# A change to a kernel

A Trainium2 kernel in raw Bass. Each change is traced through the code before it is run; then its result is given, and at the end why.

## The inputs

From the reference program:

~~~python
kernel_name = 'mk_xattn_ffn_d4_seqx_r4_4443a2'
~~~

The reference program's inputs, by name, type and shape:

~~~text
x: float32 [4, 512, 512]
ctx_512: float32 [4, 512, 128]
L0_xattn_W_k: float32 [128, 128]
L0_xattn_b_k: float32 [128]
L0_xattn_ln_gamma: float32 [512]
L0_xattn_ln_beta: float32 [512]
L0_ffn_w_gate_up: float32 [4096, 512]
L0_ffn_w_proj: float32 [512, 2048]
L1_xattn_Wq: float32 [512, 512]
L1_xattn_Wkv_expand: float32 [1024, 128]
L1_xattn_Wout: float32 [512, 512]
L1_ffn_Wg: float32 [512, 4]
L1_ffn_bg: float32 [4]
L1_ffn_W1: float32 [4, 512, 2048]
L1_ffn_W2: float32 [4, 2048, 512]
L2_ffn_router_weight: float32 [8, 512]
L2_ffn_gate_up_proj: float32 [8, 704, 512]
L2_ffn_down_proj: float32 [8, 512, 352]
L2_ffn_sh_gate_w: float32 [1408, 512]
L2_ffn_sh_up_w: float32 [1408, 512]
L2_ffn_sh_down_w: float32 [512, 1408]
L2_ffn_shared_gate_w: float32 [1, 512]
L3_ffn_wg: float32 [512, 8]
L3_ffn_w1: float32 [8, 256, 512]
L3_ffn_w2: float32 [8, 512, 256]
~~~

## The kernel

This version passes the check below. Parts that the changes do not touch are left out, as marked.

~~~python
from contextlib import ExitStack, contextmanager
import numpy as np
import concourse.bass as bass
from concourse import mybir
ALU = mybir.AluOpType
ACT = mybir.ActivationFunctionType
AX = mybir.AxisListType
F32 = mybir.dt.float32
F32R = mybir.dt.float32r
BF16 = mybir.dt.bfloat16
I32 = mybir.dt.int32
P = 128
B, S, D = 4, 512, 512
DC = D // P
TB = S // P
NT = B * TB
# ... lines 17 to 48 left out
class Room:
    def __init__(self, memory, block, psum):
        self.memory, self.block, self.psum = memory, block, psum
        self.banks = [psum[:, 512 * n:512 * (n + 1)] for n in range(8)]
    def tiles(self, n):
        return self.banks[n].rearrange("p (c q) -> p c q", q=P)
@contextmanager
def stage_room(k, joined=None):
# ... lines 57 to 60 left out
    with ExitStack() as memory:
        psum = k.ps(memory, f"psum{k.rooms}", [P, 8 * 512])
        with k.nc.Block() as block:
            yield Room(memory, block, psum)
# ... lines 65 to 71 left out
def stage_load(k, zeros):
    nc = k.nc
    with ExitStack() as ctx:
# ... lines 75 to 78 left out
        def _(sp):
            for b in range(B):
                tiles = slice(b * TB, (b + 1) * TB)
                sp.dma_start(k.x[:, tiles, :], x_rows[:, tiles, :]).then_inc(x_landed, DMA)
# ... lines 83 to 93 left out
class Quantizer:
# ... lines 95 to 97 left out
    def __init__(self, k, ctx, means, w_in, w_out, width):
# ... lines 99 to 102 left out
        self.scale, self.result, self.quant = pair("scale", BF16), pair("result", BF16), pair("quant", BF16)
# ... lines 104 to 115 left out
    def take_apart(self, act, c, s, landings):
# ... lines 117 to 121 left out
        act.activation(self.limit[s][:, :], self.mag[s][:, :], ACT.Copy, scale=1.0 / self.OVER_HALF).then_inc(self.split, 1)
    def take_means(self, act, c, s):
        act.wait_ge(self.summed, c + 1)
        act.wait_ge(self.done, c + 1)
        act.activation(self.scale[s][:, :], self.means[:, :], ACT.Copy).then_inc(self.scaled, 1)
# ... lines 127 to 132 left out
    def quantize(self, dve, c, s):
        mag, scale, step = self.mag[s][:, :], self.scale[s][:, :], self.step
        dve.wait_ge(self.scaled, c + 2)
        dve.scalar_tensor_tensor(out=self.over[:, :], in0=scale, scalar=self.LEAST, in1=self.limit[s][:, :],
                                 op0=ALU.max, op1=ALU.is_lt).then_inc(step, 1)
        dve.wait_ge(step, 3 * c + 1)
        dve.scalar_tensor_tensor(out=self.what[:, :], in0=scale, scalar=self.LEAST, in1=self.over[:, :],
# ... lines 140 to 166 left out
def stage_norm(k, nm, xT=None, tokens=None, rows=None, joined=None, beside=None, before=None, bank=0, woven=None):
    with stage_room(k, joined) as room:
# ... lines 169 to 175 left out
        if xT is not None:
            normed = [k.sb(ctx, f"{nm}_normed{u}", [P, D]) for u in range(TB)]
            turned_ps = [room.tiles(bank + u) for u in range(TB)]
# ... lines 179 to 253 left out
        def _(act):
# ... lines 255 to 259 left out
            def apply(b, s):
                for u in range(TB):
# ... lines 262 to 272 left out
                    act.activation(dst, xt, ACT.Identity, bias=shift[s][:, u:u + 1], scale=rstd[s][:, u:u + 1]).then_inc(ready, 1)
# ... lines 274 to 298 left out
        def _(pe):
            def turn(b):
# ... lines 301 to 307 left out
            if woven is not None:
                woven.pe(pe, turn, low, TB)
                return
            with pe.Fori(0, B) as b:
                turn(b)
    return (low, TB + NT), normed, [(sem, COPIES) for sem in copied]
def stage_ffn(k, nm, xT, stream, func, gated, units, unit_rows, unroll, weights_by_block=False, exact=False,
              scale=None, rms=False, store=None, beside=None, joined=None, xT_made=None,
# ... lines 316 to 324 left out
    with stage_room(k, joined) as room:
# ... lines 326 to 340 left out
        out = room.banks[0:TB]
        hid_ps = [room.banks[TB + 2 * h:TB + 2 * h + 2] for h in range(G)]
# ... lines 343 to 353 left out
        def load(sp, landed, dst, free, first, last, q, slot, index):
# ... lines 355 to 357 left out
            sp.dma_start(to, dram_row(stream, index)[:, first:last]).then_inc(landed[slot], DMA)
# ... lines 359 to 369 left out
        def split_hi(act, landed, product, raw, hi, made, q, slot, landings, first=False):
            act.wait_ge(landed[slot], DMA * landings)
            if not first:
                act.wait_ge(product, q + 1)
            act.activation(hi[slot][:, :], raw[slot][:, :], ACT.Copy).then_inc(made, 1)
        def split_lo(dve, landed, product, raw, hi, lo, hi_made, made, q, slot, landings, first=False):
            dve.wait_ge(landed[slot], DMA * landings)
            dve.wait_ge(hi_made, CR + q + 1)
            if not first:
# ... lines 379 to 441 left out
        def _(pe):
# ... lines 443 to 465 left out
            def output(b, odd, earlier, it, r, first, last):
# ... lines 467 to 473 left out
                for t in range(TB):
                    if first:
# ... lines 476 to 478 left out
                    pe.matmul(out[t][:, :], hid_hi[s][0:n, tok], w2_hi[s][0:n, :], start=first, stop=False)
# ... lines 480 to 485 left out
            def body(b, odd, earlier, it, opening):
                for r in range(unroll):
# ... lines 488 to 493 left out
                    elif not opening:
# ... lines 495 to 533 left out
        def _(dve):
            def take(b, unit, done):
                dve.wait_ge(out_product, CR + done)
                for t in range(TB):
# ... lines 538 to 542 left out
                    factor = inv[:, t:t + 1] if rms else scale(b * TB + t, unit)
                    dve.scalar_tensor_tensor(out=xt, in0=out[t][:, :], scalar=factor, in1=xt,
# ... lines 545 to 551 left out
            def body(b, odd, earlier, it, opening):
                for r in range(unroll):
# ... lines 554 to 565 left out
                    if rms:
                        first = opening and r == 0
                        dst = sumsq if first else square
                        dve.wait_ge(ssq, b + 1)
                        dve.tensor_tensor(dst[:, :], hid[s][:, :], hid[s][:, :], ALU.mult).then_inc(squared, 1)
                        if not first:
# ... lines 572 to 601 left out
def stage_xattn0(k, xT, w_in, w_out, room, xT_made, probs):
# ... lines 603 to 614 left out
    shared_ps = room.banks[4]
    kvT_ps, outT_ps, kv_ps = shared_ps, shared_ps, room.tiles(4)
    sim = room.banks[0:TB]
# ... lines 618 to 623 left out
    quantizer = Quantizer(k, ctx, room.psum[:, 5 * S:8 * S], w_in, w_out, w_out.shape[2])
# ... lines 625 to 670 left out
    def _(act):
# ... lines 672 to 682 left out
        with act.Fori(0, B) as b:
# ... lines 684 to 694 left out
            for t in range(TB):
                act.wait_ge(max_made, TB * b + t + 1)
                act.wait_ge(x_made, TB * b + t + 1)
                act.activation(probs[t][:, :], logits[:, t, :], ACT.Exp, bias=minus_max[:, t:t + 1],
# ... lines 699 to 703 left out
    def _(dve):
# ... lines 705 to 711 left out
        with dve.Fori(0, B) as b:
# ... lines 713 to 726 left out
            for t in range(TB):
# ... lines 728 to 731 left out
                dve.tensor_reduce(minus_max[:, t:t + 1], logits[:, t, :], AX.X, ALU.max, negate=True).then_inc(max_made, 1)
# ... lines 733 to 735 left out
            for t in range(TB):
# ... lines 737 to 740 left out
                dve.scalar_tensor_tensor(out=xt, in0=probs[t][:, :], scalar=inv[:, t:t + 1], in1=xt,
# ... lines 742 to 758 left out
def stage_causal_inputs(k, nm, weights_q, weights_kv, ctxT, q_parts, k_parts, c_parts, values):
    with stage_room(k) as room:
# ... lines 761 to 771 left out
        q_ps, kv_ps = room.banks[4:6], room.banks[6:8]
# ... lines 773 to 829 left out
        class Woven:
            def pe(pe, turn, x_made, x_before):
# ... lines 832 to 862 left out
                turn(0)
                turn(1)
                pe.wait_ge(wq_hi, 1)
                pe.wait_ge(wq_lo, 1)
                for b in range(B):
# ... lines 868 to 871 left out
                    if b + 2 < B:
                        turn(b + 2)
# ... lines 874 to 963 left out
def stage_attend_causal(k, nm, q_parts, k_parts, values, tops, y_g, factor):
    HD, H, PARTS = HEAD1, 2, 3
    USED = PARTS * HD
    PAIRS = H * TB
    RING, SLOTS, LEAD, AHEAD = PAIRS, 8, 3, 6
    OW = P // H
    ROUND = GROUPS // B
    ROUNDS = (GROUPS - 1 - AHEAD) // ROUND
    LOADS, PUTS = 2 * PARTS, H
    FIRST, LAST, MOVE, RES = (5, 7), (0, 2), 2, 5
    MASKED = -1e30
    TURNS = 3
    with stage_room(k) as room:
# ... lines 977 to 979 left out
        qT = [sb(f"qT{r}", [P, H, S], F32R) for r in range(SLOTS)]
        kT = [sb(f"kT{r}", [P, H, S], F32R) for r in range(SLOTS)]
        vals = [sb(f"vals{r}", [P, TB, H, OW]) for r in range(SLOTS)]
        probs = [sb(f"probs{n}", [P, S]) for n in range(RING)]
        resT = sb("resT", [P, S])
        maxima, inv = sb("maxima", [P, H, TB]), sb("inv", [P, TB, H])
        split = sb("split", [P, 2 * H, 2, TB], F32R)
        across = [sb(f"across{r}", [P, 4 * H * TB]) for r in range(2)]
        gap = sb("gap", [P, PAIRS])
        ident16, mask = sb("ident16", [P, P], BF16), sb("mask", [P, P], BF16)
        score, scoreT, res = room.banks[0:4], room.banks[4:4 + TURNS], room.banks[7]
        turn = room.tiles(4 + (RES + 1) % TURNS)
        landed, put, v_landed = ([k.sems(ctx, nm, f"{n}{r}")[0] for r in range(SLOTS)] for n in ("landed", "put", "v_landed"))
        (keys_cleared, cleared, consts, scored, maxed, max_split, max_turned, max_out, scoredT, exped, selected, valued, res_moved, turned_res,
         inv_made, finished) = k.sems(
            ctx, nm, "keys_cleared cleared consts scored maxed max_split max_turned max_out scoredT exped selected valued res_moved turned_res "
            "inv_made finished")
        def all_slots(engine, slot):
# ... lines 998 to 1001 left out
            for s in range(ROUND * ROUNDS + 1, GROUPS):
                slot(s, s - ROUND * ROUNDS, ROUNDS, GROUPS - 1 - s)
        def is_first(s):
            return isinstance(s, int) and s == 0
        def use(place, j):
# ... lines 1007 to 1011 left out
        def turn_of(n):
            return (n if n <= RES else n + 1) % TURNS
        @block.vector
        def _(dve):
            for r in range(SLOTS):
                dve.memset(kT[r][USED:USED + 2, :, :].bitcast(F32), -1.0).then_inc(keys_cleared, 1)
# ... lines 1018 to 1029 left out
        def _(sp):
            def load(place, j):
                b, n = batch_piece(place, j)
                r, tokens = place % SLOTS, bass.ds(b * S, S)
                for tile, (hi, lo), order in ((qT[r], q_parts, (0, 1, 0)), (kT[r], k_parts, (0, 0, 1))):
# ... lines 1035 to 1044 left out
            def put_max(place, g):
# ... lines 1046 to 1048 left out
                for h in range(H):
                    dst = qT[r][USED:USED + 2, h, :].bitcast(F32).rearrange("o (t b i) -> o t b i", t=TB, b=TB)
                    sp.dma_start(dst, rows[h]).then_inc(put[r], DMA)
            for g in range(LEAD):
# ... lines 1053 to 1056 left out
            load(LEAD, 0)
# ... lines 1058 to 1060 left out
            for g in range(LEAD + 1, AHEAD):
# ... lines 1062 to 1074 left out
        def _(pe):
            pe.sem_inc(valued, RING)
            def scores(g, place, j, n):
                t, h = tile_head(n)
                r, width = place % SLOTS, P * (t + 1)
                if n == 0:
                    pe.wait_ge(landed[r], LOADS * DMA * (use(place, j) + 1))
                pe.wait_ge(maxed, PAIRS * g + n + 1)
                pe.matmul(score[n % 4][:, 0:width], qT[r][0:USED, h, t * P:(t + 1) * P], kT[r][0:USED, h, 0:width], start=True, stop=True)
                pe.matmul(score[n % 4][:, t * P:width], ident16[:, :], mask[:, :], start=False, stop=True,
                          skip_group_check=True).then_inc(scored, 1)
            def scores_T(g, place, j, n):
                t, h, r = n // H, n % H, place % SLOTS
                if n == 0:
                    pe.wait_ge(put[r], PUTS * DMA * (use(place, j) + 1))
                if n == 0 and not is_first(g):
                    pe.wait_ge(finished, g)
                elif n > 0:
                    pe.wait_ge(exped, PAIRS * g + (n if n <= RES else n + 1))
                pe.matmul(scoreT[turn_of(n)][:, 0:S - t * P], kT[r][0:USED + 2, h, t * P:(t + 1) * P], qT[r][0:USED + 2, h, t * P:S],
                          start=True, stop=True).then_inc(scoredT, 1)
            def results(g, place, j, t):
                if t == 0:
                    pe.wait_ge(v_landed[place % SLOTS], DMA * (use(place, j) + 1))
                    if not is_first(g):
                        pe.wait_ge(res_moved, g)
                for h in range(H):
                    n = t * H + h
                    pe.wait_ge(selected, PAIRS * g + n + 1)
                    pe.matmul(res[h * OW:(h + 1) * OW, t * P:S], vals[place % SLOTS][:, t, h, :], probs[n][:, 0:S - t * P],
                              start=(t == 0), stop=(t == TB - 1), tile_position=(0, h * OW), skip_group_check=True).then_inc(valued, 1)
            def turn_results():
                for t in range(TB):
                    mm = pe.transpose(turn[:, t, :], resT[:, t * P:(t + 1) * P], k.ident[:, :])
                mm.then_inc(turned_res, 1)
            pe.wait_ge(consts, CONSTS)
            for g in range(LEAD):
                for n in range(PAIRS):
                    scores(g, g, 0, n)
            pe.wait_ge(keys_cleared, SLOTS)
            def slot(s, place, j, ahead):
                first = is_first(s)
                for n in range(PAIRS):
                    scores_T(s, place, j, n)
                    if ahead >= LEAD:
                        scores(s + LEAD, place + LEAD, j, n)
                    if n in LAST and not first:
# ... lines 1122 to 1124 left out
                    if n == RES and not first:
                        pe.wait_ge(res_moved, s)
                        pe.wait_ge(exped, PAIRS * s + RES + 1)
                        turn_results()
            all_slots(pe, slot)
            results(GROUPS - 1, GROUPS - 1 - ROUND * ROUNDS, ROUNDS, 2)
            results(GROUPS - 1, GROUPS - 1 - ROUND * ROUNDS, ROUNDS, 3)
            pe.wait_ge(res_moved, GROUPS)
            pe.wait_ge(finished, GROUPS)
            turn_results()
        @block.scalar
        def _(act):
            act.sem_inc(exped, 2)
            def move_res(g):
                act.wait_ge(valued, RING + PAIRS * (g + 1))
                if not is_first(g):
                    act.wait_ge(turned_res, g)
                act.activation(resT[:, :], res[:, :], ACT.Copy).then_inc(res_moved, 1)
            def slot(s, place, j, ahead):
                for n in range(PAIRS):
                    width = S - n // H * P
                    act.wait_ge(scoredT, PAIRS * s + n + 1)
                    act.wait_ge(valued, PAIRS * s + n + 1)
                    act.activation(probs[n][:, 0:width], scoreT[turn_of(n)][:, 0:width], ACT.Exp, scale=factor).then_inc(exped, 1)
                    if n == MOVE and not is_first(s):
                        move_res(s - 1)
            all_slots(act, slot)
            move_res(GROUPS - 1)
        @block.gpsimd
        def _(pool):
            def slot(s, place, j, ahead):
                for n in range(PAIRS):
                    pool.wait_ge(exped, 2 + PAIRS * s + n + 1)
                    pool.tensor_tensor(gap[:, n:n + 1], k.ones[:, 0:1], k.ones[:, 0:1], ALU.mult)
                    pool.affine_select(out=probs[n][:, 0:P], in_=probs[n][:, 0:P], compare_op=ALU.is_ge, fill=0.0, base=0,
                                       pattern=[[1, P]], channel_multiplier=-1).then_inc(selected, 1)
            all_slots(pool, slot)
        @block.vector
        def _(dve):
            dve.sem_inc(maxed, 4)
            dve.sem_inc(finished, 1)
            dve.wait_ge(consts, CONSTS)
            def maximum(g, n):
                t, h = tile_head(n)
                dve.wait_ge(scored, PAIRS * g + n + 1)
                dve.tensor_reduce(maxima[:, h, t:t + 1], score[n % 4][:, 0:P * (t + 1)], AX.X, ALU.max).then_inc(maxed, 1)
            def split_maxima(g, place):
                hi, lo = split[:, 0:H, 0, :], split[:, 0:H, 1, :]
                dve.wait_ge(maxed, 4 + PAIRS * (g + 1))
                if not (isinstance(g, int) and g < 1):
                    dve.wait_ge(max_turned, g)
                dve.tensor_copy(hi, maxima[:, :, :]).then_inc(max_split, 1)
                dve.wait_ge(max_split, 2 * g + 1)
                dve.tensor_tensor(lo, maxima[:, :, :], hi.bitcast(F32), ALU.subtract).then_inc(max_split, 1)
                dve.wait_ge(max_split, 2 * g + 2)
                if not (isinstance(g, int) and g < 2):
                    dve.wait_ge(max_out, DMA * (g - 1))
                dve.transpose(across[place % 2][:, :], split[:, :, :, :].rearrange("p h o t -> p (h o t)").bitcast(F32)).then_inc(max_turned, 1)
            def finish(g):
                dve.wait_ge(turned_res, g + 1)
                r = turn[:, :, :].rearrange("p t (h o) -> p t h o", h=H)
                dve.reciprocal(inv[:, :, :], r[:, :, :, HD]).then_inc(inv_made, 1)
                dve.wait_ge(inv_made, g + 1)
                dst = y_g[:, bass.ds(g, 1), :, :].rearrange("p o t (h d) -> p (o t) h d", h=H)
                dve.tensor_tensor(dst, r[:, :, :, 0:HD], inv[:, :, :].rearrange("p t (h o) -> p t h o", o=1).to_broadcast([P, TB, H, HD]),
                                  ALU.mult).then_inc(finished, 1)
            for g in range(LEAD):
                for n in range(PAIRS):
                    maximum(g, n)
                if g < 2:
                    split_maxima(g, g)
            def slot(s, place, j, ahead):
                if ahead >= 2:
                    split_maxima(s + 2, place + 2)
                for n in range(PAIRS):
                    if ahead >= LEAD:
                        maximum(s + LEAD, n)
                    if n == RES and not is_first(s):
                        finish(s - 1)
            all_slots(dve, slot)
            finish(GROUPS - 1)
def stage_attend_shared(k, nm, ctx_g, q_hi, q_lo, k_hi, k_lo, tops, factor, queries):
    HD, H, PARTS = HEAD2, 4, 3
# ... lines 1208 to 1221 stand in the diff
            return k.sb(ctx, f"{nm}_{name}", shape, dt)
        xT = [sb(f"xT_{part}", [P, DC, N], F32R) for part in ("hi", "lo")]
        qT = [sb(f"qT{r}", [P, 2, S], F32R) for r in range(SLOTS)]
        kT = [sb(f"kT{r}", [P, S], F32R) for r in range(SLOTS)]
        vals = [sb(f"vals{r}", [P, TB, OW]) for r in range(2)]
        probs = [sb(f"probs{n}", [P, S]) for n in range(RING)]
        resT = sb("resT", [P, S])
        maxima, inv = [sb(f"maxima{r}", [P, H, TB]) for r in range(2)], sb("inv", [P, TB, H])
# ... lines 1230 to 1237 stand in the diff
            ctx, nm, "cleared consts spilled scored maxed max_split max_turned max_out scoredT exped valued vals_kept res_moved turned_res "
            "inv_made finished added")
        def head_tile(n):
# ... lines 1241 to 1250 stand in the diff
                dve.memset(kT[r][:, :].bitcast(F32), -1.0).then_inc(cleared, 1)
            for r in range(2):
                dve.memset(vals[r][:, :, :], 0.0).then_inc(consts, 1)
            dve.wait_ge(consts, 2)
            for r in range(2):
                dve.memset(vals[r][:, :, HD:HD + 1], 1.0).then_inc(consts, 1)
        made, before = queries(room, xT)
        @block.sync
        def _(sp):
            def spill(b):
                sp.wait_ge(made, before + TB * (b + 1))
                part = slice(b * S, (b + 1) * S)
                for dst, src in zip((q_hi, q_lo), xT):
                    sp.dma_start(dst.rearrange("(c p) t -> p c t", p=P)[:, :, part], src[:, :, part].bitcast(F32)).then_inc(spilled, DMA)
            def load(g):
                b, n = g // PER, g % PER
                r, tokens = g % SLOTS, slice(b * S, (b + 1) * S)
                if n == 0:
                    sp.wait_ge(spilled, 2 * DMA * (b + 1))
                for par in range(2):
                    for i, src in enumerate((q_hi, q_lo, q_hi)):
                        at = HALF * par + HD * i
                        rows = src[n * H * HD:(n + 1) * H * HD, tokens].rearrange("(jj par d) t -> par d jj t", jj=2, par=2)
                        sp.dma_start(qT[r][at:at + HD, :, :].bitcast(F32), rows[par]).then_inc(landed[r], DMA)
                    for i, src in enumerate((k_hi, k_hi, k_lo)):
                        at = HALF * par + HD * i
                        sp.dma_start(kT[r][at:at + HD, :].bitcast(F32), src[n * HD:(n + 1) * HD, tokens]).then_inc(landed[r], DMA)
            def send_max(g):
                sp.wait_ge(max_turned, g + 1)
                sp.dma_start(tops[g % 4, :, :], across[g % 2][:, :]).then_inc(max_out, DMA)
            def put_max(g):
                r = g % SLOTS
                sp.wait_ge(max_out, DMA * (g + 1))
                rows = tops[g % 4, :, :].rearrange("(b h o t) i -> h o t b i", b=TB, h=H, o=2)
                for jj in range(2):
                    for par in range(2):
                        at = HALF * par + USED
                        dst = qT[r][at:at + 2, jj, :].bitcast(F32).rearrange("o (t b i) -> o t b i", t=TB, b=TB)
                        sp.dma_start(dst, rows[2 * jj + 1 - par]).then_inc(put[r], DMA)
            sp.wait_ge(cleared, SLOTS)
            spill(0)
            for g in range(3):
                load(g)
            for g in range(PUT):
                send_max(g)
                put_max(g)
                if 3 + g < AHEAD:
                    load(3 + g)
            for g in range(3 + PUT, AHEAD):
                load(g)
            spill(1)
            for s in range(GROUPS):
                if s + PUT < GROUPS:
                    send_max(s + PUT)
                    put_max(s + PUT)
                if s + AHEAD < GROUPS:
                    load(s + AHEAD)
                if s % PER == 0 and s // PER + 2 < B:
                    spill(s // PER + 2)
        @block.tensor
        def _(pe):
            pe.sem_inc(valued, RING)
            pe.sem_inc(turned_res, 1)
            def scores(g, n):
                jj, par, t = head_tile(n)
# ... lines 1316 to 1338 stand in the diff
                    pe.wait_ge(vals_kept, g + 1)
                    if g > 0:
# ... lines 1341 to 1350 stand in the diff
            pe.wait_ge(consts, 4)
            for g in range(LEAD):
                for n in range(PAIRS):
                    scores(g, n)
            pe.wait_ge(made, before + N // P)
            for s in range(GROUPS):
                for n in range(PAIRS):
                    scores_T(s, n)
                    if s + LEAD < GROUPS:
                        scores(s + LEAD, n)
                    if n == LAST and s > 0:
                        results(s - 1, TB - 1)
                    if n in VALUES:
# ... lines 1364 to 1377 stand in the diff
                act.activation(resT[:, :], res[:, :], ACT.Copy).then_inc(res_moved, 1)
            for s in range(GROUPS):
# ... lines 1380 to 1402 stand in the diff
                    dve.wait_ge(max_out, DMA * (g - 1))
# ... lines 1404 to 1409 stand in the diff
                dve.wait_ge(added, g + 1)
# ... lines 1411 to 1434 stand in the diff
                pool.wait_ge(max_split, 2 * g + 1)
                pool.tensor_tensor(lo, top, hi.bitcast(F32), ALU.subtract).then_inc(max_split, 1)
            def keep_values(g):
                if g > 1:
                    pool.wait_ge(valued, RING + PAIRS * (g - 1))
                pool.tensor_copy(vals[g % 2][:, :, 0:HD], ctx_g[:, g, :, :]).then_inc(vals_kept, 1)
            def add(g):
                b, n = g // PER, g % PER
                pool.wait_ge(finished, g + 2)
                xt = k.x[:, b * TB:(b + 1) * TB, n * H * HD:(n + 1) * H * HD]
                pool.tensor_tensor(xt, xt, result[:, :, :], ALU.add).then_inc(added, 1)
            pool.wait_ge(consts, 4)
            keep_values(0)
            for g in range(PUT):
                split_maxima(g)
            for s in range(GROUPS):
                if s + PUT < GROUPS:
                    split_maxima(s + PUT)
                if s + 1 < GROUPS:
                    keep_values(s + 1)
                if s > 0:
                    add(s - 1)
            add(GROUPS - 1)
def stage_project(k, nm, q_g, weights, beside):
    PIECES = q_g.shape[1] // B
    with stage_room(k) as room:
        ctx, block = room.memory, room.block
        raw, w_hi, w_lo = k.sb(ctx, f"{nm}_raw", [P, DC, D]), k.sb(ctx, f"{nm}_w_hi", [P, DC, D], F32R), k.sb(ctx, f"{nm}_w_lo", [P, DC, D], F32R)
        fed = [k.sb(ctx, f"{nm}_fed{s}", [P, D]) for s in range(2)]
        hi = [k.sb(ctx, f"{nm}_hi{s}", [P, DC, P], F32R) for s in range(2)]
        lo = [k.sb(ctx, f"{nm}_lo{s}", [P, DC, P], F32R) for s in range(2)]
        gap = k.sb(ctx, f"{nm}_gap", [P, TB])
        turned_ps, out = [room.tiles(s) for s in range(2)], room.banks[2:4]
        landed, w_hi_made, w_lo_made, fed_made, turned, hi_made, lo_made, product, taken = k.sems(
            ctx, nm, "landed w_hi_made w_lo_made fed_made turned hi_made lo_made product taken")
        def place(b, t):
            return of_batch(q_g, b, t)
        @block.sync
        def _(sp):
            sp.dma_start(raw[:, :, :], weights).then_inc(landed, DMA)
            sp.wait_ge(landed, DMA)
            beside(sp)
        @block.scalar
        def _(act):
            act.wait_ge(landed, DMA)
            act.activation(w_hi[:, :, :], raw[:, :, :], ACT.Copy).then_inc(w_hi_made, 1)
        @block.vector
        def _(dve):
            dve.wait_ge(w_hi_made, 1)
            dve.tensor_tensor(w_lo[:, :, :], raw[:, :, :], w_hi[:, :, :].bitcast(F32), ALU.subtract).then_inc(w_lo_made, 1)
        @block.gpsimd
        def _(pool):
            one = k.ones[:, 0:D // PIECES].rearrange("p (o f) -> p o f", o=1).to_broadcast([P, PIECES, D // PIECES])
            with pool.Fori(0, B) as b:
                for t in range(TB):
                    pool.wait_ge(turned, TB * b + t + 1)
                    pool.tensor_tensor(gap[:, t:t + 1], k.ones[:, 0:1], k.ones[:, 0:1], ALU.mult)
                    pool.tensor_tensor(fed[t % 2][:, :].rearrange("p (n f) -> p n f", n=PIECES), place(b, t), one, ALU.mult).then_inc(fed_made, 1)
        @block.tensor
        def _(pe):
            pe.sem_inc(turned, 2)
            def turn(b, t):
                s = t % 2
                pe.wait_ge(fed_made, TB * b + t + 1)
                pe.wait_ge(lo_made, TB * b + t + 1)
                for c in range(DC):
                    mm = pe.transpose(turned_ps[s][:, c, :], fed[s][:, c * P:(c + 1) * P], k.ident[:, :])
                mm.then_inc(turned, 1)
            def multiply(b, t):
                s = t % 2
                pe.wait_ge(taken, TB * b + t + 1)
                pe.wait_ge(hi_made, TB * b + t + 1)
                pe.wait_ge(lo_made, 2 + TB * b + t + 1)
                for c in range(DC):
                    for i, (lhs, w) in enumerate(((hi, w_hi), (hi, w_lo), (lo, w_hi))):
                        mm = pe.matmul(out[s][:, :], lhs[s][:, c, :], w[:, c, :], start=(c == 0 and i == 0), stop=(c == DC - 1 and i == 2))
                mm.then_inc(product, 1)
            pe.wait_ge(w_hi_made, 1)
            pe.wait_ge(w_lo_made, 1)
            def body(b, first):
                for t in range(TB):
                    turn(b, t)
                    if t > 0:
                        multiply(b, t - 1)
                    elif not first:
# ... lines 1520 to 1533 left out
        def _(dve):
# ... lines 1535 to 1541 left out
            def body(b, first):
                for t in range(TB):
# ... lines 1544 to 1549 left out
                    elif not first:
# ... lines 1551 to 1555 left out
def stage_route(k, nm, xT, weights, experts, top, probs, choice=None, bias=None, gates=0, straight=False, joined=None,
                xT_made=None, early=None):
    E, R = experts, experts + (1 if gates else 0)
    with stage_room(k, joined) as room:
# ... lines 1560 to 1567 left out
        columns_ps, turned_ps = room.banks[0][0:R, :], room.tiles(1)
        zeroed, landed, w_hi_made, w_lo_made, product, columns_made, turned, taken, compared, step, exped = k.sems(
            ctx, nm, "zeroed landed w_hi_made w_lo_made product columns_made turned taken compared step exped")
# ... lines 1571 to 1613 left out
        def _(act):
# ... lines 1615 to 1621 left out
            act.activation(exps[:, :, :], shifted[:, :, :], ACT.Exp).then_inc(exped, 1)
            if gates:
                act.activation(probs[:, :, E:E + gates], logits[:, :, E:R].to_broadcast([P, NT, gates]), ACT.Sigmoid).then_inc(exped, 1)
                act.wait_ge(exped, 2)
        @block.vector
        def _(dve):
# ... lines 1628 to 1638 left out
            dve.tensor_reduce(top1[:, :], lg, AX.X, ALU.max).then_inc(step, 1)
# ... lines 1640 to 1651 left out
            dve.tensor_reduce(rank[:, :, :], beats[:, :, :, :].rearrange("p j t e -> p t e j"), AX.X, ALU.add).then_inc(step, 1)
# ... lines 1653 to 1655 left out
            dve.wait_ge(exped, 1)
            dve.tensor_tensor(kept[:, :, :], exps[:, :, :], chosen[:, :, :], ALU.mult).then_inc(step, 1)
            dve.wait_ge(step, n + 5)
            dve.tensor_reduce(total[:, :], kept[:, :, :], AX.X, ALU.add).then_inc(step, 1)
# ... lines 1660 to 1662 left out
            p = probs[:, :, 0:E]
# ... lines 1664 to 1670 left out
            if gates:
                dve.wait_ge(exped, 2)
def emit_picks(dve, step, n, choice, top, keeps, slot, probs, number, tiles, last, slots, homes, factors):
    picked, part, has, at, none = tiles
    for c in range(top):
        dve.scalar_tensor_tensor(out=picked, in0=choice, scalar=float(c), in1=keeps, op0=ALU.is_equal, op1=ALU.mult).then_inc(step, 1)
        dve.wait_ge(step, n + 1)
        dve.tensor_reduce(has, picked, AX.X, ALU.add).then_inc(step, 1)
        dve.tensor_tensor(part, picked, slot, ALU.mult).then_inc(step, 1)
        dve.wait_ge(step, n + 3)
        dve.tensor_reduce(at, part, AX.X, ALU.add).then_inc(step, 1)
# ... lines 1682 to 1684 left out
        dve.tensor_tensor(part, picked, probs, ALU.mult).then_inc(step, 1)
# ... lines 1686 to 1688 left out
        dve.tensor_reduce(factors[:, c, :], part, AX.X, ALU.add).then_inc(step, 1)
# ... lines 1690 to 1697 left out
def stage_capacity(k, nm, probs, choice, top, slots, homes, factors):
    nc = k.nc
    E, CAP = EXPERTS1, CAP1
    LAST = E * CAP
    WAYS, ROUNDS = 7, 10
    with ExitStack() as ctx:
        score = k.sb(ctx, f"{nm}_score", [P, E, NT])
# ... lines 1705 to 1709 left out
        best, room = k.sb(ctx, f"{nm}_best", [P, E]), k.sb(ctx, f"{nm}_room", [P, E])
        above, tied, kept, before, place, fits, ones = (k.sb(ctx, f"{nm}_{n}", [P, E, NT]) for n in (
            "above", "tied", "kept", "before", "place", "fits", "ones"))
# ... lines 1713 to 1747 left out
        def _(dve):
# ... lines 1749 to 1751 left out
            p_of, chose = (t[:, :, 0:E].rearrange("p t e -> p e t") for t in (probs, chosen))
            dve.scalar_tensor_tensor(out=score[:, :, :], in0=chose, scalar=-1.0, in1=p_of, op0=ALU.add, op1=ALU.add).then_inc(step, 1)
# ... lines 1754 to 1760 left out
            with dve.Fori(0, ROUNDS) as i:
# ... lines 1762 to 1767 left out
                dve.tensor_tensor(hits[:, :, :, :], score[:, :, :].rearrange("p e (o t) -> p e o t", o=1).to_broadcast(shape),
                                  tried.rearrange("p e (w o) -> p e w o", o=1).to_broadcast(shape), ALU.is_ge).then_inc(bit, 1)
                dve.wait_ge(bit, n + 2)
                dve.tensor_reduce(counts[:, :, :], hits[:, :, :, :], AX.X, ALU.add).then_inc(bit, 1)
# ... lines 1772 to 1776 left out
                dve.tensor_reduce(best[:, :], fitting[:, :, :], AX.X, ALU.max).then_inc(bit, 1)
# ... lines 1778 to 1781 left out
            def places(n, first):
                dve.tensor_tensor_scan(before[:, :, :].rearrange("p e t -> p (e t)"), ones[:, :, :].rearrange("p e t -> p (e t)"),
                                       sums[:, first, :, :].rearrange("p e t -> p (e t)"), 0.0, ALU.mult, ALU.add).then_inc(step, 1)
                dve.wait_ge(step, n + 1)
                dve.tensor_tensor(before[:, :, :], before[:, :, :], sums[:, first, :, :], ALU.subtract).then_inc(step, 1)
                dve.wait_ge(step, n + 2)
                dve.tensor_tensor(place[:, :, :], before[:, :, :], sums[:, first + 1, :, :], ALU.add).then_inc(step, 1)
# ... lines 1789 to 1792 left out
            dve.tensor_tensor(above[:, :, :], score[:, :, :], over_tiles(smallest), ALU.is_gt).then_inc(step, 1)
            dve.tensor_tensor(tied[:, :, :], score[:, :, :], over_tiles(smallest), ALU.is_equal).then_inc(step, 1)
            dve.wait_ge(summed, 1)
            dve.tensor_reduce(best[:, :], sums[:, 0, :, :], AX.X, ALU.add).then_inc(step, 1)
# ... lines 1797 to 1810 left out
            emit_picks(dve, step, 17 + E, choice[:, :, :], top, kept[:, :, :].rearrange("p e t -> p t e"), slot[:, :, :], probs[:, :, 0:E],
                       number[:, :], (picked[:, :, :], part[:, :, :], has[:, :], at[:, :], none[:, :]), LAST, slots, homes, factors)
def stage_spread(k, nm, probs, choice, top, slots, homes, factors, table, joined=None):
    E, C = EXPERTS2, len(HID2)
    LAST = BLOCKS2 * BLOCK2
    SHIFT = BLOCK2.bit_length() - 1
    with stage_room(k, joined) as room:
        ctx, block = room.memory, room.block
        chosen, before, place, ones, slot_e = (k.sb(ctx, f"{nm}_{n}", [P, E, NT]) for n in ("chosen", "before", "place", "ones", "slot_e"))
# ... lines 1820 to 1827 left out
        sums = room.banks[2][:, 0:2 * E * NT].rearrange("p (s e t) -> p s e t", s=2, e=E)
# ... lines 1829 to 1845 left out
        def _(dve):
# ... lines 1847 to 1883 left out
            dve.tensor_reduce(owner[:, :], begun[:, :, :], AX.X, ALU.add).then_inc(step, 1)
# ... lines 1885 to 1888 left out
            emit_picks(dve, step, picks_from, choice[:, :, :], top, chosen[:, :, :].rearrange("p e t -> p t e"),
                       slot_e[:, :, :].rearrange("p e t -> p t e"), probs[:, :, 0:E], number[:, :],
                       (picked[:, :, :], part[:, :, :], has[:, :], at[:, :], none[:, :]), LAST, slots, homes, factors)
    return step, picks_from + 10 * top
def emit_dispatch(pool, rows, slots, top, gathered, last, sent, after=()):
# ... lines 1894 to 1900 left out
def stage_turn(k, nm, rows, xT, joined, rows_made):
    U = 4
    with stage_room(k, joined) as room:
        ctx, block = room.memory, room.block
        raw = [k.sb(ctx, f"{nm}_raw{u}", [P, D]) for u in range(U)]
        turned_ps = [room.tiles(u) for u in range(U)]
        landed = k.sems(ctx, nm, " ".join(f"landed{u}" for u in range(U)))
        turned, high, low = k.sems(ctx, nm, "turned high low")
        tiles = rows.rearrange("(t p) d -> t p d", p=P)
        @block.sync
        def _(sp):
            sp.wait_ge(*rows_made)
            with sp.Fori(0, NT // U) as j:
                for u in range(U):
                    sp.wait_ge(turned, U * j + u + 1)
                    sp.dma_start(raw[u][:, :], dram_row(tiles, U * j + u)).then_inc(landed[u], DMA)
# ... lines 1917 to 1975 left out
def stage_experts(k, nm, stream, table, gathered, y, func, fetched, scratch):
# ... lines 1977 to 1979 left out
    with ExitStack() as ctx:
# ... lines 1981 to 2018 left out
        def _(pe):
            pe.sem_inc(hid_product, C)
            pe.sem_inc(out_product, C)
            def turn(b):
# ... lines 2023 to 2058 left out
            turn(0)
            with pe.Fori(0, BLOCKS2) as b:
                hidden(b, 0)
                for c in range(1, C):
                    hidden(b, c)
                    if c == C - 1:
                        turn(b + 1)
# ... lines 2066 to 2068 left out
        def _(act):
# ... lines 2070 to 2082 left out
            def take(b, first):
                act.wait_ge(out_product, C * b + 2 * C)
                if not first:
# ... lines 2086 to 2090 left out
            def body(b, last, position):
                if position > 0:
                    take(b - 1, position == 1)
                for c in range(C):
# ... lines 2095 to 2105 left out
                    elif not last:
# ... lines 2107 to 2118 left out
        def _(dve):
# ... lines 2120 to 2133 left out
            def body(b, last):
                for c in range(C):
# ... lines 2136 to 2145 left out
                    elif not last:
# ... lines 2147 to 2154 left out
def stage_store(k, out):
    with ExitStack() as ctx:
# ... lines 2157 to 2159 left out
        def _(sp):
            out_rows = out.rearrange("b (t p) d -> p (b t) d", p=P)
            for b in range(B):
                tiles = slice(b * TB, (b + 1) * TB)
                sp.dma_start(out_rows[:, tiles, :], k.x[:, tiles, :]).then_inc(stored, DMA)
            sp.wait_ge(stored, B * DMA)
GROUPS = B * 8
HEAD1, HEAD2 = 32, 16
EXPERTS3 = 8
SHARED = 2
# ... lines 2170 to 2172 left out
def build_program(nc, dram, out):
# ... lines 2174 to 2176 left out
    with ExitStack() as program:
# ... lines 2178 to 2202 left out
        with ExitStack() as ctx:
            stage_causal_inputs(k, "n2", dram["wq1"], dram["wkv1"], dram["ctxT"], (scratch["q_hi"], scratch["q_lo"]),
                                (scratch["k1_hi"], scratch["k1_lo"]), (scratch["k_hi"], scratch["k_lo"]), scratch["values1"])
            y_g = k.sb(ctx, "a1_y", [P, GROUPS, TB, 2 * HEAD1])
# ... lines 2207 to 2211 left out
        ctx_g = k.sb(program, "ctx_g", [P, GROUPS, TB, HEAD2])
# ... lines 2213 to 2217 left out
        with ExitStack() as ctx:
            slots = k.sb(ctx, "f1_slots", [P, 2, NT], I32)
            with ExitStack() as rows_ctx:
                rows = k.sb(rows_ctx, "f1_rows", [P, NT, D])
                probs, choice = (k.sb(rows_ctx, f"f1_{n}", [P, NT, EXPERTS1]) for n in ("probs", "choice"))
                with ExitStack() as xT_ctx:
                    xT = transposed(xT_ctx, "r1")
                    with stage_room(k) as room:
                        made, _, _ = stage_norm(k, "n3", xT=xT, rows=rows, joined=room)
                        stage_route(k, "rt1", xT, dram["router1"], EXPERTS1, 2, probs, choice=choice, bias=dram["bias1"], joined=room,
                                    xT_made=made, early=lambda: room.block.sync(fetch_ctx))
                stage_capacity(k, "cap1", probs, choice, 2, slots, homes1, factors1)
                xT = transposed(rows_ctx, "f1")
                answers = scratch["answers1"][0:N, :].rearrange("(t p) d -> t p d", p=P)
                with stage_room(k) as room:
                    xT_made = []
                    def turn(start):
                        start()
                        xT_made.extend(stage_turn(k, "tn1", scratch["gathered1"], xT, room, (k.dispatched[0], 2 * NT * DMA)))
                    stage_ffn(k, "ffn1", xT, dram["stream1"], ACT.Gelu, False, 1, [P] * 16, 2, weights_by_block=True, joined=room,
                              between=turn, xT_made=xT_made, store=lambda t: dram_row(answers, t),
                              beside=lambda pool: emit_dispatch(pool, rows, slots, 2, scratch["gathered1"], N, k.dispatched[0]))
        stage_clear(k)
        with ExitStack() as ctx:
# ... lines 2242 to 2250 left out
            for layer in (2, 3):
# ... lines 2252 to 2256 left out
                with ExitStack() as q_ctx:
                    flat_q = k.sb(q_ctx, f"a{layer}_q", [P, NT * D]) if layer == 2 else None
                    if layer == 2:
# ... lines 2260 to 2263 left out
                        with ExitStack() as xT_ctx:
# ... lines 2265 to 2268 left out
                            with stage_room(k) as room:
# ... lines 2270 to 2280 left out
                                stage_ffn(k, "ffn2a", xT, dram["shared2a"], ACT.Silu, True, 1, [P] * SHARED_A, SHARED_A, joined=room, xT_made=made,
                                          buffers=buffers, scale=lambda t, unit: flat2[:, bass.ds(t * (EXPERTS2 + SHARED) + EXPERTS2 + unit, 1)],
                                          between=route, beside=dispatch, buffers_free=copied)
                            stage_experts(k, "exp2", stream2, table, scratch["gathered2"], scratch["answers2"], ACT.Silu, k.fetched, flat_q)
                            with stage_room(k) as room:
# ... lines 2286 to 2295 left out
                                stage_ffn(k, "ffn2b", xT, dram["shared2b"], ACT.Silu, True, 1, [P] * SHARED_B, SHARED_B, joined=room,
                                          scale=lambda t, unit: flat2[:, bass.ds(t * (EXPERTS2 + SHARED) + EXPERTS2 + SHARED // 2 + unit, 1)],
                                          beside=combiner.gather, beside_vector=combine)
                        stage_clear(k)
                    else:
                        with ExitStack() as xT_ctx:
# ... lines 2302 to 2304 left out
                            with stage_room(k) as room:
                                made, buffers, _ = stage_norm(k, "n7", xT=xT, joined=room)
                                stage_ffn(k, "ffn3", xT, dram["stream3"], ACT.Relu, False, EXPERTS3, [P, P], 2, joined=room, xT_made=made, buffers=buffers,
                                          between=lambda start: stage_route(k, "rt3", xT, dram["router3"], EXPERTS3, 4, weight, straight=True,
                                                                            joined=room, xT_made=made, early=start),
                                          scale=lambda t, unit: flat3[:, bass.ds(t * EXPERTS3 + unit, 1)])
# ... lines 2311 to 2326 left out
def lay_out(x, ctx_512, L0_xattn_W_k, L0_xattn_b_k, L0_xattn_ln_gamma, L0_xattn_ln_beta, L0_ffn_w_gate_up, L0_ffn_w_proj,
# ... lines 2328 to 2332 left out
    return {
# ... lines 2334 to 2340 left out
        "ctx_g": np.ascontiguousarray(ctx_512.reshape(B, TB, P, 8, HEAD2).transpose(2, 0, 3, 1, 4).reshape(P, GROUPS, TB, HEAD2)),
# ... lines 2342 to 2359 left out
~~~

## The check

Each version is built for the chip and then run in the instruction-level simulator with its race detector on. The run must end, and the outputs must be finite and agree with the reference within bounds. A version can fail by a data race, a semaphore race, a deadlock, NaN or inf, wrong values, a read of memory that it has not written, or a refusal by the build. The simulator fills memory that was never written with NaN and refuses most reads of bytes that still belong to an earlier tile.

## Change 1, to the kernel above

~~~diff
--- before.py
+++ after.py
@@ -1208,14 +1208,13 @@
     USED = PARTS * HD
     HALF = P // 2
     PAIRS = H * TB
-    SETS = [(n, 2 if n % 4 == 0 else 1) for n in range(PAIRS) if n % 4 != 1]
     RING, SLOTS, LEAD, AHEAD = 2 * H, 8, 3, 6
     PUT = LEAD - 1
     OW = P // H
     PER = GROUPS // B
     LOADS, PUTS = 2 * PARTS * 2, H
     LAST, VALUES, MOVE, RES = 3, (7, 11, 15), 3, 7
-    TURNS = 3
+    SCORES, TURNS = 3, 4
     with stage_room(k) as room:
         ctx, block = room.memory, room.block
         def sb(name, shape, dt=F32):
@@ -1230,8 +1229,7 @@
         split = sb("split", [P, H, 2, TB], F32R)
         across = [sb(f"across{r}", [P, 2 * H * TB]) for r in range(2)]
         result = sb("result", [P, TB, H * HD])
-        score, scoreT, res = room.banks[0:4], room.banks[4:4 + TURNS], room.banks[7]
-        turn = room.tiles(4 + (RES + 1) % TURNS)
+        score, scoreT, res = room.banks[0:SCORES], room.banks[SCORES:SCORES + TURNS], room.banks[7]
         landed, put = ([k.sems(ctx, nm, f"{n}{r}")[0] for r in range(SLOTS)] for n in ("landed", "put"))
         (cleared, consts, spilled, scored, maxed, max_split, max_turned, max_out, scoredT, exped, valued, vals_kept, res_moved, turned_res,
          inv_made, finished, added) = k.sems(
@@ -1241,10 +1239,21 @@
             return n // (PAIRS // 2), 1 - n % 2, n % (PAIRS // 2) // 2
         def half(par, count):
             return slice(HALF * par, HALF * par + count)
-        def set_of(n):
-            return sum(first <= n for first, _ in SETS) - 1
-        def turn_of(n):
-            return (n if n <= RES else n + 1) % TURNS
+        def score_of(g, n):
+            return score[(PAIRS * g + n) % SCORES]
+        def use_of(g, n):
+            return (PAIRS + 1) * g + (n if n <= RES else n + 1)
+        def turn_of(g):
+            return (PAIRS + 1) * (g + 1) + RES + 1
+        def turn_tiles(g):
+            return room.tiles(SCORES + turn_of(g) % TURNS)
+        def wait_for_bank(pe, use):
+            g, n = divmod(use - TURNS, PAIRS + 1)
+            if n == RES + 1:
+                if g > 0:
+                    pe.wait_ge(finished, g + 1)
+            elif g >= 0:
+                pe.wait_ge(exped, PAIRS * g + (n if n <= RES else n - 1) + 1)
         @block.vector
         def _(dve):
             for r in range(SLOTS):
@@ -1316,23 +1325,15 @@
                 r = g % SLOTS
                 if n == 0:
                     pe.wait_ge(landed[r], LOADS * DMA * (g // SLOTS + 1))
-                if n % 4 != 1:
-                    pe.wait_ge(maxed, len(SETS) * g + set_of(n) + 1)
-                mm = pe.matmul(score[n % 4][:, :], qT[r][half(par, USED), jj, t * P:(t + 1) * P], kT[r][half(par, USED), :],
-                               start=True, stop=True)
-                if n % 4 != 0:
-                    mm.then_inc(scored, 1)
+                pe.wait_ge(maxed, PAIRS * g + n + 1)
+                pe.matmul(score_of(g, n)[:, :], qT[r][half(par, USED), jj, t * P:(t + 1) * P], kT[r][half(par, USED), :],
+                          start=True, stop=True).then_inc(scored, 1)
             def scores_T(g, n):
                 t, h, r = n // H, n % H, g % SLOTS
                 if n == 0:
                     pe.wait_ge(put[r], PUTS * DMA * (g // SLOTS + 1))
-                if n < 2:
-                    pe.wait_ge(exped, PAIRS * g + n + 1)
-                elif n > 2:
-                    pe.wait_ge(exped, PAIRS * g + (n + 1 if RES < n < RES + TURNS else n))
-                if n == RES + TURNS and g > 0:
-                    pe.wait_ge(finished, g + 1)
-                pe.matmul(scoreT[turn_of(n)][:, :], kT[r][half(h % 2, USED + 2), t * P:(t + 1) * P], qT[r][half(h % 2, USED + 2), h // 2, :],
+                wait_for_bank(pe, use_of(g, n))
+                pe.matmul(scoreT[use_of(g, n) % TURNS][:, :], kT[r][half(h % 2, USED + 2), t * P:(t + 1) * P], qT[r][half(h % 2, USED + 2), h // 2, :],
                           start=True, stop=True).then_inc(scoredT, 1)
             def results(g, t):
                 if t == 0:
@@ -1341,10 +1342,11 @@
                         pe.wait_ge(res_moved, g)
                 for h in range(H):
                     n = t * H + h
-                    pe.wait_ge(exped, 2 + PAIRS * g + n + 1)
+                    pe.wait_ge(exped, PAIRS * g + n + 1)
                     pe.matmul(res[h * OW:(h + 1) * OW, :], vals[g % 2][:, t, :], probs[n % RING][:, :],
                               start=(t == 0), stop=(t == TB - 1), tile_position=(0, h * OW), skip_group_check=True).then_inc(valued, 1)
-            def turn_results():
+            def turn_results(g):
+                turn = turn_tiles(g)
                 for t in range(TB):
                     mm = pe.transpose(turn[:, t, :], resT[:, t * P:(t + 1) * P], k.ident[:, :])
                 mm.then_inc(turned_res, 1)
@@ -1364,14 +1366,13 @@
                         results(s, VALUES.index(n))
                     if n == RES and s > 0:
                         pe.wait_ge(res_moved, s)
-                        pe.wait_ge(exped, PAIRS * s + n + 1)
-                        turn_results()
+                        wait_for_bank(pe, turn_of(s - 1))
+                        turn_results(s - 1)
             results(GROUPS - 1, TB - 1)
             pe.wait_ge(res_moved, GROUPS)
-            turn_results()
+            turn_results(GROUPS - 1)
         @block.scalar
         def _(act):
-            act.sem_inc(exped, 2)
             def move_res(g):
                 act.wait_ge(valued, RING + PAIRS * (g + 1))
                 act.wait_ge(turned_res, g + 1)
@@ -1380,23 +1381,21 @@
                 for n in range(PAIRS):
                     act.wait_ge(scoredT, PAIRS * s + n + 1)
                     act.wait_ge(valued, PAIRS * s + n + 1)
-                    act.activation(probs[n % RING][:, :], scoreT[turn_of(n)][:, :], ACT.Exp, scale=factor).then_inc(exped, 1)
+                    act.activation(probs[n % RING][:, :], scoreT[use_of(s, n) % TURNS][:, :], ACT.Exp, scale=factor).then_inc(exped, 1)
                     if n == MOVE and s > 0:
                         move_res(s - 1)
             move_res(GROUPS - 1)
         @block.vector
         def _(dve):
-            dve.sem_inc(maxed, 3)
+            dve.sem_inc(maxed, SCORES)
             dve.sem_inc(added, 1)
             dve.sem_inc(finished, 1)
             dve.wait_ge(consts, 4)
-            def max_set(g, m):
-                n, banks = SETS[m]
+            def maximum(g, n):
                 jj, par, t = head_tile(n)
                 h = 2 * jj + 1 - par
-                dve.wait_ge(scored, len(SETS) * g + m + 1)
-                scores = room.psum[:, 512 * (n % 4):512 * (n % 4 + banks)].rearrange("p (h s) -> p h s", h=banks)
-                dve.tensor_reduce(maxima[g % 2][:, h:h + banks, t], scores, AX.X, ALU.max).then_inc(maxed, 1)
+                dve.wait_ge(scored, PAIRS * g + n + 1)
+                dve.tensor_reduce(maxima[g % 2][:, h:h + 1, t], score_of(g, n)[:, :], AX.X, ALU.max).then_inc(maxed, 1)
             def turn_maxima(g):
                 dve.wait_ge(max_split, 2 * g + 2)
                 if g > 1:
@@ -1404,6 +1403,7 @@
                 dve.transpose(across[g % 2][:, :], split[:, :, :, :].rearrange("p h o t -> p (h o t)").bitcast(F32)).then_inc(max_turned, 1)
             def finish(g):
                 dve.wait_ge(turned_res, g + 2)
+                turn = turn_tiles(g)
                 r = turn[:, :, :].rearrange("p t (h o) -> p t h o", h=H)
                 dve.reciprocal(inv[:, :, :], r[:, :, :, HD]).then_inc(inv_made, 1)
                 dve.wait_ge(inv_made, g + 1)
@@ -1411,24 +1411,24 @@
                 dve.tensor_tensor(result[:, :, :].rearrange("p t (h d) -> p t h d", h=H), r[:, :, :, 0:HD],
                                   inv[:, :, :].rearrange("p t (h o) -> p t h o", o=1).to_broadcast([P, TB, H, HD]), ALU.mult).then_inc(finished, 1)
             for g in range(LEAD):
-                for m in range(len(SETS)):
-                    max_set(g, m)
+                for m in range(PAIRS):
+                    maximum(g, m)
                     if m == 0 and g > 0:
                         turn_maxima(g - 1)
             for s in range(GROUPS):
-                for m in range(len(SETS)):
+                for m in range(PAIRS):
                     if s + LEAD < GROUPS:
-                        max_set(s + LEAD, m)
+                        maximum(s + LEAD, m)
                     if m == 0 and s + PUT < GROUPS:
                         turn_maxima(s + PUT)
-                    if m == set_of(RES) and s > 0:
+                    if m == RES and s > 0:
                         finish(s - 1)
             finish(GROUPS - 1)
         @block.gpsimd
         def _(pool):
             def split_maxima(g):
                 hi, lo, top = split[:, :, 0, :], split[:, :, 1, :], maxima[g % 2][:, :, :]
-                pool.wait_ge(maxed, 3 + len(SETS) * (g + 1))
+                pool.wait_ge(maxed, SCORES + PAIRS * (g + 1))
                 if g > 0:
                     pool.wait_ge(max_turned, g)
                 pool.tensor_tensor(hi, top, k.ones[:, 0:H * TB].rearrange("p (h t) -> p h t", h=H), ALU.mult).then_inc(max_split, 1)
~~~

### Trace

1. The diff, hunk by hunk, all in `stage_attend_shared`.
 - Constants: `SETS` goes; `SCORES, TURNS = 3, 4`.
 - Banks: `score` goes from banks 0-3 to 0-2, `scoreT` from 4-6 to 3-6; `res` stays in 7; the fixed `turn` tile goes.
 - Helpers: `score_of`, `use_of`, `turn_of(g)`, `turn_tiles`, `wait_for_bank` are new.
 - TensorE `scores`: every matmul waits on `maxed` and increments `scored`.
 - `scores_T`, `results`, `turn_results`: new bank indices and `exped` counts.
 - ScalarE: `act.sem_inc(exped, 2)` goes; the source bank becomes `use_of(s, n) % TURNS`.
 - VectorE: `maximum(g, n)` reduces one bank; `maxed` starts at 3; `finish` picks its bank by group.
 - GpSimd: `split_maxima` waits `SCORES + PAIRS * (g + 1)`.

2. Numbering. PAIRS is 16, RES is 7, GROUPS is 32. In slot s, n = 0..7 take uses 17s..17s+7, and n = 8..15 take 17s+9..17s+16. `turn_of(s - 1)` is 17s+8, exactly the gap, and TensorE issues that turn after n = 7 of slot s. Issue order therefore equals use order. The final turn, `turn_of(31)`, is 552, after the last score use 543. Bank = 3 + use % 4 lies in 3..6 and never reaches `res`.

3. Does `wait_for_bank` name the right earlier use? It inspects use − 4.
 - Uses 0..3 give g = −1 with n = 13..16: no wait, and none of these banks has an earlier use here.
 - Slot 0, n = 4 (use 4): (0, 0), `exped >= 1`, the Exp of n = 0.
 - Slot 5, n = 12 (use 98): 94 = 17·5 + 9, so `exped >= 80 + 8 + 1`, the Exp of n = 8. Correct.
 - Slot 5 turn (use 93): 89 = 17·5 + 4, `exped >= 85`, the Exp of n = 4. Correct.
 - Slot 5, n = 11 (use 97): 93 is the turn; `finished >= 6`. `finished` starts at 1 and `finish(4)` makes it 6. Correct.

4. Slot 0 has no turn, so use 12 (n = 11) falls on n == 8 with g == 0 and waits for nothing. Is its bank, last filled by use 4, still being read? Use 11 (n = 10) came earlier on TensorE and waited `exped >= 8`, which covers the Exp of n = 4. That earlier wait closes it.

5. The final turn has no `wait_for_bank`. Bank index 552 % 4 = 0, previous use 548 does not exist, since score uses stop at 543; its last user is use 540, n = 12 of slot 31. `results(GROUPS - 1, TB - 1)` waits up to `exped >= 512`, every Exp. The last turn in that bank was at slot 28, and `finished >= 29` was waited on there at n = 11. Nothing is open.

6. The removed offset of 2 on `exped`. `results` now waits `PAIRS * g + n + 1`, the exact number of Exps through n. The other printed users in this stage are `wait_for_bank` and ScalarE's increments. The causal stage has its own `act.sem_inc(exped, 2)` and its own semaphore.

7. Score ring. `scores(g, n)` with i = 16g + n waits `maxed >= i + 1`; three are given, so maxima through i − 3 are complete. Bank i % 3 was last used by i − 3. For i = 0, 1, 2 the initial 3 suffices; for i = 3, maximum 0 must be done. At g = 1, n = 0: i = 16, bank 1, previous i = 13, also bank 1, as the continuous index requires. `maximum` waits `scored >= i + 1` and reads the same `score_of`. Consecutive scores use opposite row halves, but live ones are in different banks; the Trainium skill forbids different row tiles in one bank only when they overlap, and the VectorE read lies between reuses.

8. Maxima content. `head_tile(n)` gives h = 2jj + n % 2 and t = n % 8 // 2; n = 0..15 covers all 4 × 4 positions once. The output `[P, 1]` matches the X reduction of `[P, 512]`. `split_maxima(g)` waits 3 + 16(g + 1), all maxima of g. Overwriting `maxima[(s+3) % 2]` follows `turn_maxima(s + 1)`, which waited for that group's split in slot s − 1; in the prologue `turn_maxima(0)` precedes group 2. Closed.

9. Bank 3 is now a `scoreT` bank. Do `queries` and the attention collide there? The call's body is left out. The old version already wrote banks 0-3 in the LEAD scores before `pe.wait_ge(made, before + N // P)`, and the new LEAD scores use a subset, 0-2. `scores_T`, hence bank 3, starts after that wait, as banks 4-6 did. No new early write arises.

10. Deadlock, a middle slot s.
 - Exp of n waits until the result of global index 16s + n − 8 is done. Exp 4..7 need `results(s - 1, 3)`, issued at n = 3; Exp 8..11 need `results(s, 0)`, issued at n = 7; Exp 12..15 need `results(s, 1)` at n = 11.
 - TensorE n = 8 needs Exp 5; n = 12 needs Exp 8; slot s + 1 n = 0..3 needs Exp 12..15. All are enabled earlier.
 - The turn needs `res_moved >= s`: ScalarE moves after Exp 3, with `valued` from n = 3.
 - n = 11 needs `finish(s - 1)`. VectorE reaches it after `maximum(s + 3, 7)`, whose score was issued at TensorE n = 7; `finish` then waits for the turn, issued next. `scores(s + 3, 10)` needs maximum 7, before `finish`; the one at 11 comes after the same wait.
 - `added` for `finish(s - 1)` comes from `add(s - 2)`, needing `finished >= s`, set in slot s − 1.
 No cycle appears. In the tail, `maximum` stops but `finish` still runs at m == 7.

11. Does `load(s + 6)` still follow the readers of its slot? It follows `max_turned >= s + 3`, whose transpose follows `maximum(s + 3, 0)`, hence a score issued after all of `scores_T(s - 2)`. Matmuls complete in program order by the Trainium skill, so the slot is free.

12. `finish` and the turn agree: both call `turn_tiles(g)`; `turned_res >= g + 2` with one given means turn g. The next writer of the bank is n = 11 of that slot, behind `finished`.

13. Weighing: no fault found. The riskiest access is TensorE writing use 17s + 12 over the turned results; `pe.wait_ge(finished, g + 1)` closes it, and slot 0 is closed by the wait at use 11. The forecast is a pass, with some doubt left for the unprinted `queries`.

Verdict before the run: it passes the check (chance of passing: 91 in 100).

### Result

The version passed the check. It also gave the right result on a Trainium2 chip.

## Why change 1 passed

A near version deadlocked:

~~~text
DeadlockException: Deadlock detected!
simulate(): machine quiescent with 15 timeline(s) still parked — deadlock:
  The program has branches, so an instruction said to be still to come may never run.
  Core 0: PE is stuck at I-13062 (Matmult, kernel.py:1351): at2_exped (Sem193) is 512 and must be >= 517. Everything found on this core that adds to it has run; ACT I-14696 (Activation, kernel.py:1385) is the last in program order.
  Core 0: PL is stuck at I-16271 (TensorTensor, kernel.py:1446): at2_finished (Sem153) is 32 and must be >= 33. DVE I-15983 (TensorTensor, kernel.py:1412) would add 1, but comes 2 instructions after I-15980, where DVE is stuck.
[cut]
~~~

From that version to this one:

~~~diff
--- before.py
+++ after.py
@@ -1371,5 +1371,4 @@
             results(GROUPS - 1, TB - 1)
             pe.wait_ge(res_moved, GROUPS)
-            wait_for_bank(pe, turn_of(GROUPS - 1))
             turn_results(GROUPS - 1)
         @block.scalar
~~~

The easiest place to break is the last transpose, after all slots. `wait_for_bank` assumes that use − TURNS was really issued. `use_of` for the last score gives 17 · 31 + 16 = 543, but `turn_of(GROUPS - 1)` is 552, so 548 falls in slot 32, which does not exist.

The near version called `wait_for_bank(pe, turn_of(GROUPS - 1))`. `divmod(548, 17)` is (32, 4), so it waited for `exped` ≥ 16 · 32 + 4 + 1 = 517. ScalarE makes exactly 512 Exps, and the initial 2 is gone. The message prints these numbers for PE I-13062: 512, must be ≥ 517. PL then waits for `finished` 33 at 32, because DVE is parked before the increment of the last `finish`, likely on `turned_res`.

This version has only `pe.wait_ge(res_moved, GROUPS)` there. The bank is still safe: its last user is use 540, n = 12 of slot 31, and `pe.wait_ge(exped, PAIRS * g + n + 1)` in the last `results` reaches 512. Inside the loop, `pe.wait_ge(finished, g + 1)` guards the bank of a turn, and `exped` guards the others. The rule, that a wait must be reachable by increments that exist, comes from the code and the message.

The trace in hindsight. The forecast was right. Step 5 decided it: it computed 552, saw that 548 does not exist, and closed the bank through use 540 and `exped >= 512`; the recount agrees, and the near version's 517 follows from that missing use. Steps 3, 4, 7, 10 and 12 recount correctly: for instance slot 5, n = 12 waits 89, and slot 0, n = 11 is covered by `exped >= 8` one use earlier. Step 9 rested partly on the body of `queries`, which is left out; the pass settles for the simulator that bank 3 does not collide there, and the chip run gave the right result.

To carry over. When a wait is derived from "use number minus ring size", evaluate it by hand for the uses outside the regular loop, above all the final one, and check that the count it demands can still be reached and that another wait covers the bank's true last user.
